# A change to a kernel

A Trainium2 kernel in raw Bass. Each change is traced through the code before it is run; then its result is given, and at the end why.

## The inputs

The reference program's inputs, by name, type and shape:

~~~text
L0_attn_x: float32 [2, 2048, 512]
L0_attn_norm_scale: float32 [512]
L0_attn_in_proj_w: float32 [512, 2312]
L0_attn_conv_weight: float32 [4, 1024]
L0_attn_conv_bias: float32 [1024]
L0_attn_A_log: float32 [8]
L0_attn_dt_bias: float32 [8]
L0_attn_D: float32 [1024]
L0_attn_out_proj_w: float32 [1024, 512]
L0_ffn_router_w: float32 [64, 512]
L0_ffn_router_bias: float32 [64]
L0_ffn_gate_w: float32 [64, 128, 512]
L0_ffn_up_w: float32 [64, 128, 512]
L0_ffn_down_w: float32 [64, 512, 128]
L0_ffn_sh_gate_w: float32 [2, 512, 512]
L0_ffn_sh_up_w: float32 [2, 512, 512]
L0_ffn_sh_down_w: float32 [2, 512, 512]
~~~

## The kernel

This version passes the check below. Parts that the changes do not touch are left out, as marked.

~~~python
from contextlib import ExitStack
import concourse.bass as bass
from concourse import mybir
ALU = mybir.AluOpType
ACT = mybir.ActivationFunctionType
F32 = mybir.dt.float32
F32R = mybir.dt.float32r
BF16 = mybir.dt.bfloat16
U32 = mybir.dt.uint32
AX_X = mybir.AxisListType.X
P = 128
BATCH, SEQ, D = 2, 2048, 512
T = BATCH * SEQ
KD = D // P
E, K, F, CAP = 64, 4, 128, 64
SLOTS = E * CAP
ROW = D + 2 * K + 1
R_WEIGHT, R_SLOT, R_TOKEN = D, D + K, D + 2 * K
FS = 1024
CF = FS // P
TILES = T // P
# ... lines 22 to 25 left out
BS = 256
NS = T // BS
TS = BS // P
UN = CF // 2
POS = 3 * UN
XB = 3
PIECE = 2048
SHW = 2 * KD * FS + CF * D
# ... lines 34 to 37 left out
EW = KD * 2 * F + D
# ... lines 39 to 46 left out
DI, NH, DS, CONV = 1024, 8, 128, 4
# ... lines 48 to 61 left out
LINE = 256
# ... lines 63 to 74 left out
class Region:
    def __init__(self, nc, tag, first):
        self.nc, self.tag, self.next = nc, tag, first
    def __call__(self, name, shape, dt=F32, like=None, past=0):
# ... lines 79 to 81 left out
        if like is not None:
            self.next += (like + past - self.next) % LINE
        at = self.next
        self.next += (size + 31) // 32 * 32
        return self.nc.alloc_sbuf_tensor_at(f"{self.tag}_{name}", shape, dt, offset=at)
class Phase:
    def __init__(self, nc):
        self.nc, self.taken = nc, []
    def __call__(self, name):
        self.taken.append(self.nc.alloc_semaphore(name=name))
        return self.taken[-1]
    def __enter__(self):
        return self
    def __exit__(self, *failure):
        if failure[0] is None:
            self.nc.clear_and_free_semaphores(self.taken)
            self.nc.all_engine_barrier()
def make_constants(nc, c, pool):
    built = c.built
    g = nc.gpsimd
    g.memset(c.ones[:], 1.0).then_inc(built, 1)
    g.memset(c.ident[:], 0.0).then_inc(built, 1)
    g.memset(c.neg_half[:], -0.5).then_inc(built, 1)
    g.memset(c.keep[:], 1.0).then_inc(built, 1)
    g.memset(c.cut[:], 0.0).then_inc(built, 1)
    g.memset(c.fold[:], 0.0).then_inc(built, 1)
    g.memset(c.picks[:], 0.0).then_inc(built, 1)
    pool.wait_ge(built, 7)
    g.memset(c.keep[:, NM // 2:NM // 2 + 1], 0.0).then_inc(built, 1)
    g.memset(c.cut[:, NM // 2:NM // 2 + 1], -1e30).then_inc(built, 1)
    g.affine_select(out=c.ident[:], in_=c.ident[:], compare_op=ALU.not_equal, fill=1.0, base=0,
                    pattern=[[-1, P]], channel_multiplier=1).then_inc(built, 1)
    g.affine_select(out=c.upto[:], in_=c.ones[:], compare_op=ALU.is_ge, fill=0.0, base=0,
                    pattern=[[1, P]], channel_multiplier=-1).then_inc(built, 1)
    g.affine_select(out=c.before[:], in_=c.ones[:], compare_op=ALU.is_ge, fill=0.0, base=-1,
                    pattern=[[1, P]], channel_multiplier=-1).then_inc(built, 1)
    g.affine_select(out=c.fold[:], in_=c.fold[:], compare_op=ALU.not_equal, fill=1.0, base=0,
                    pattern=[[-1, E]], channel_multiplier=1).then_inc(built, 1)
    g.affine_select(out=c.picks[:], in_=c.picks[:], compare_op=ALU.not_equal, fill=1.0, base=0,
                    pattern=[[-1, NH]], channel_multiplier=1).then_inc(built, 1)
    pool.wait_ge(built, 14)
    g.affine_select(out=c.fold[:], in_=c.fold[:], compare_op=ALU.not_equal, fill=1.0, base=-E,
                    pattern=[[-1, E]], channel_multiplier=1).then_inc(built, 1)
    g.affine_select(out=c.picks[:], in_=c.picks[:], compare_op=ALU.not_equal, fill=1.0, base=-LO_AT,
                    pattern=[[-1, NH]], channel_multiplier=1).then_inc(built, 1)
    g.iota(c.token_no[:], pattern=[[P, TILES]], base=1, channel_multiplier=1,
           allow_small_or_imprecise_dtypes=True).then_inc(built, 1)
    g.iota(c.slot_no[:], pattern=[[P, PAIRS]], base=0, channel_multiplier=1,
           allow_small_or_imprecise_dtypes=True).then_inc(built, 1)
    g.iota(c.spare_row[:], pattern=[[0, 1]], base=T, channel_multiplier=1,
           allow_small_or_imprecise_dtypes=True).then_inc(built, 1)
    g.tensor_copy(c.ones_bf[:], c.ones[:]).then_inc(built, 1)
    g.iota(c.expert_no[:], pattern=[[1, E]], base=0, channel_multiplier=0,
           allow_small_or_imprecise_dtypes=True).then_inc(built, 1)
    pool.wait_ge(built, c.BUILT)
def ffn(nc, tag, c, sems, src, acc, xg, turned, shw, routw, routb, ew, first_token, clear_slots, merge_all, prior=None):
    if prior is None:
        order, slot_of, late = [0, 1, 4, 2, 3, 5], [0, 1, 2, 0, 1, 2], {0: [4, 5]}
    else:
        order, slot_of, late = [0, 1, 2, 4, 3, 5], [0, 2, 0, 2, 0, 2], {0: [3], 1: [4], 2: [5]}
    src_r = src[0:T, :].rearrange("(b j p) d -> b p j d", p=P, j=TR)
    src_s = src[0:T, :].rearrange("(b j p) d -> b p j d", p=P, j=TS)
    acc_s = acc[0:T, :].rearrange("(b j p) d -> b p j d", p=P, j=TS)
    odd_s = acc[HALF:HALF + T, :].rearrange("(b j p) d -> b p j d", p=P, j=TS)
    xg_q = xg.rearrange("(q p) d -> q p d", p=P)
    with ExitStack() as ctx:
        def ps(name, shape, dt=F32):
            return ctx.enter_context(nc.psum_tensor(f"{name}_{tag}", shape, dt))
        f = Names()
        f.follow, f.sems = None, {}
        def sem(name):
            f.sems[name] = sems(name)
            return f.sems[name]
        sb = Region(nc, tag, c.first_byte)
        w_hi, w_lo = sb("w_hi", [P, SHW], F32R), sb("w_lo", [P, SHW], F32R)
        w_at, gap = c.first_byte, LINE - 64
        sb = Region(nc, tag, c.first_byte + SHARED_AT)
        hts_hi, hts_lo = [None, None], [None, None]
        hts_hi[0], hts_lo[0] = sb("hts_hi0", [P, KD, BS], F32R, w_at, gap), sb("hts_lo0", [P, KD, BS], F32R, w_at, gap)
        sb = Region(nc, tag, c.first_byte + HS_AT)
# ... lines 162 to 171 stand in the diff
        rbias, zeros = rt("rbias", [P, E]), rt("zeros", [P, ROW])
        xr = rt("xr", [P, TR, D])
        hr = [rt(f"hr{u}", [P, TR, ROW]) for u in range(HR)]
        htr_hi, htr_lo = rt("htr_hi", [P, 2, BR], F32R, w_at), rt("htr_lo", [P, 2, BR], F32R, w_at)
        logit_t = rt("logit_t", [P, BR])
        biased, expo = rt("biased", [P, TR, E]), rt("expo", [P, TR, E])
        top_logit = rt("top_logit", [P, TR])
        best, best_no = rt("best", [P, TR, 8]), rt("best_no", [P, TR, 8], U32)
        choice = rt("choice", [P, TR, K])
        onehot, picked = rt("onehot", [P, TR, K, E]), rt("picked", [P, TR, K, E])
        chosen = rt("chosen", [P, TR, E], BF16)
        chosen_before, chosen_sum = rt("chosen_before", [P, E], BF16), rt("chosen_sum", [P, E])
        place = rt("place", [P, TR, E])
        slot = rt("slot", [P, TR * K])
        weight, wsum = rt("weight", [P, TR, K]), rt("wsum", [P, TR])
        slot_now = [rt(f"slot_now{u}", [P, TR * K], U32) for u in range(HR)]
        ex = Region(nc, tag, c.first_byte + ROUTED_AT)
        rows = [ex(f"rows{u}", [P, ROW]) for u in range(EU)]
        w = [ex(f"ew{u}", [P, 2, EW]) for u in range(EU)]
        xt = ex("xt", [P, 2, KD, P])
        esilu, eprod, pt = ex("esilu", [P, 2, F]), ex("eprod", [P, 2, F]), ex("pt", [P, 2, P])
        f.pairs_end = ex.next
        y = [ex(f"y{u}", [P, D]) for u in range(EY)]
        spare2 = ex("spare2", [P, 1])
        taken, past, hit, weight_of = ex("taken", [P, 1]), ex("past", [P, 1]), ex("hit", [P, K]), ex("weight_of", [P, 1])
        half_w, row_no = ex("half_w", [P, PAIRS]), ex("row_no", [P, PAIRS], U32)
        p_shapes = {"p_gate": [P, 2, BS], "p_up": [P, 2, BS], "p_out": [P, TS, D], "p_ts": [P, 2, BS],
                    "p_x0": [P, D], "p_x1": [P, D], "p_x2": [P, D]}
        p_order = ("p_x1", "p_x2", "p_out", "p_up", "p_x0", "p_ts", "p_gate") if prior else tuple(p_shapes)
        banks = {name: ps(name, p_shapes[name]) for name in p_order}
        p_gate, p_up, p_out, p_ts, p_x0, p_x1, p_x2 = (banks[name] for name in p_shapes)
        p_logit = p_x2[:, 0:TR * E].rearrange("p (j e) -> p j e", e=E)
        p_count = p_x2[:, TR * E:2 * TR * E].rearrange("p (j e) -> p j e", e=E)
        piece_loaded = [sem(f"piece_loaded{i}") for i in range(3)]
        small_loaded, w_hi_done, w_lo_done, r_split = sem("small_loaded"), sem("w_hi_done"), sem("w_lo_done"), sem("r_split")
        zeros_set, slots_cleared, acc_cleared = sem("zeros_set"), sem("slots_cleared"), sem("acc_cleared")
        xs_loaded, x_stored = [sem(f"xs_loaded{u}") for u in range(XB)], sem("x_stored")
        late_loaded = sem("late_loaded")
        turned_stored, hts_loaded = [sem(f"turned_stored{u}") for u in range(2)], sem("hts_loaded")
        hs_mid, hs_ready, ts_full = sem("hs_mid"), sem("hs_ready"), sem("ts_full")
        hts_hi_ready, hts_ready = sem("hts_hi_ready"), sem("hts_ready")
        gate_full, up_full, silu_ready, prod_ready = sem("gate_full"), sem("up_full"), sem("silu_ready"), sem("prod_ready")
        act_hi_ready, act_ready, down_done, acc_ready = sem("act_hi_ready"), sem("act_ready"), sem("down_done"), sem("acc_ready")
        xr_loaded, xr_half, var_ready, mean_ready, rstd_ready, hr_ready = (
            sem("xr_loaded"), sem("xr_half"), sem("var_ready"), sem("mean_ready"), sem("rstd_ready"), sem("hr_ready"))
        tr_full, htr_hi_ready, htr_ready, lt_done = sem("tr_full"), sem("htr_hi_ready"), sem("htr_ready"), sem("lt_done")
        logit_t_ready, logits_full, shifted_ready, expo_ready = (
            sem("logit_t_ready"), sem("logits_full"), sem("shifted_ready"), sem("expo_ready"))
        chosen_ready, count_full, count_read, slot_ready, routed = (
            sem("chosen_ready"), sem("count_full"), sem("count_read"), sem("slot_ready"), sem("routed"))
        rows_sent = [sem(f"rows_sent{u}") for u in range(HR)]
        rows_loaded, w_loaded = [sem(f"rows_loaded{u}") for u in range(EU)], [sem(f"w_loaded{u}") for u in range(EU)]
        xt_full, xt_ready, gu_full, esilu_ready = sem("xt_full"), sem("xt_ready"), sem("gu_full"), sem("esilu_ready")
        weight_ready, row_no_ready, eprod_ready = sem("weight_ready"), sem("row_no_ready"), sem("eprod_ready")
        pt_full, pt_ready, y_full, y_ready = sem("pt_full"), sem("pt_ready"), sem("y_full"), sem("y_ready")
        added, merged, merged_near, last_read = sem("added"), sem("merged"), sem("merged_near"), sem("last_read")
        LAST_READ = 32 if merge_all else 16
        dve_step = sem("dve_step")
        wgu = lambda t: t[:, 0:2 * KD * FS].rearrange("p (n g k f) -> p n g k f", n=CF, g=2, k=KD)
        wd = lambda t: t[:, 2 * KD * FS:SHW].rearrange("p (c d) -> p c d", c=CF)
        r_raw = picked[:, 0, :, :]
        r_view = r_raw
        stage = [hr[1][:, :, :].rearrange("p j d -> p (j d)")[:, 0:PIECE],
                 xs[:, 1:3, :, :].rearrange("p b j d -> p (b j d)"),
                 hr[2][:, :, :].rearrange("p j d -> p (j d)")[:, 0:PIECE]]
        turned_in = lambda b, half: p_gate if b == 0 and half == 1 else p_ts
        norms = lambda at: at // TS + 1 if at < TR else at // TR + 2
        uses = lambda o: slot_of[:o + 1].count(slot_of[o])
        stored = lambda r: r - FROM_MEMORY[0] // 2 + 1 if 2 * r in FROM_MEMORY else 0
        own = lambda b: len([e for e in range(b + 1) if e not in FROM_MEMORY])
        loaded = lambda b: ((xs_loaded[b % XB], 16 * (b // XB + 1)) if b < LATE else
                            (late_loaded, 16 * (b - LATE + 1)))
        flat2 = lambda t: t.rearrange("p m t -> p (m t)")
        def begins(g):
            u, p = divmod(g, 3)
            q = 2 * (u - PAIR_UNIT) + (p == 2)
            return q if p != 1 and 0 <= q <= PAIRS else None
        def turns_rows(g):
            u, p = divmod(g, 3)
            q = 2 * (u - PAIR_UNIT) + p
# ... lines 252 to 271 left out
        def sync(sp):
# ... lines 273 to 291 left out
            def store_turned(r, k):
                if stored(r) > 0:
                    for i, (part, ready) in enumerate(((htr_hi, htr_hi_ready), (htr_lo, htr_ready))):
                        sp.wait_ge(ready, r * KD + k + 1)
                        sp.dma_start(turned[2 * r:2 * r + 2, :, i, k * BS:(k + 1) * BS].rearrange("b p t -> p b t"),
# ... lines 297 to 310 left out
            def load_first_rows(half):
                tiles = slice(half * TS, (half + 1) * TS)
                sp.dma_start(xr[:, tiles, :], src_r[0][:, tiles, :]).then_inc(xr_loaded if half else xr_half, 16)
# ... lines 314 to 382 left out
        def gpsimd(pool):
            g_ = nc.gpsimd
            def inv_std(r):
                for at, n in [(0, TS), (TS, TS)] if r == 0 else [(r * TR, TR)]:
                    pool.wait_ge(var_ready, norms(at))
                    g_.tensor_tensor(rstd[:, at:at + n], var_eps[:, at:at + n], c.neg_half[:, 0:n],
# ... lines 389 to 398 left out
            def clear_acc(i):
                first = (NR + 1) * BS
                n = (2 * HALF - first) // (CLEARS * P)
                at = first + i * n * P
                pool.dma_start(acc[at:at + n * P, :].rearrange("(p a) d -> p a d", p=P),
                               zeros[:, 0:D].unsqueeze(1).to_broadcast([P, n, D])).then_inc(acc_cleared, 16)
# ... lines 405 to 420 left out
            def program():
# ... lines 422 to 431 left out
                for b in range(1, NR + 1):
                    each = 4 if b == NR else 2
                    for u in range(UN):
                        for half, full in enumerate((gate_full, up_full)):
                            n = 2 * u + half
# ... lines 437 to 466 left out
                last = xs[:, (NS - 1) % XB, :, :]
                pool.dma_start(last, acc_s[NS - 1], accum_op=ALU.add).then_inc(last_read, 16)
                if merge_all:
                    merge((NS - 2) * BS, BS, merged_near)
# ... lines 471 to 473 left out
                    pool.dma_start(last, odd_s[NS - 1], accum_op=ALU.add).then_inc(last_read, 16)
# ... lines 475 to 486 left out
        def scalar(act):
            a = nc.scalar
            def split(o):
# ... lines 490 to 493 left out
                a.activation(w_hi[:, i * PIECE:(i + 1) * PIECE], stage[slot_of[o]], ACT.Copy).then_inc(w_hi_done, 1)
            def normed(b):
# ... lines 496 to 503 left out
                for j in range(TS):
                    at = b * TS + j
                    a.activation(hs[:, j, :], rows_of[:, j, :], ACT.Identity,
                                 bias=neg_mean[:, at:at + 1]).then_inc(hs_mid, 1)
                for j in range(TS):
                    at = b * TS + j
                    act.wait_ge(hs_mid, own(b) * TS - TS + j + 1)
                    a.activation(hs[:, j, :], hs[:, j, :], ACT.Identity,
                                 scale=rstd[:, at:at + 1]).then_inc(hs_ready, 1)
            def turned_s(b, half):
                act.wait_ge(ts_full, 2 * own(b) - 1 + half)
                a.activation(hts_hi[b % 2][:, 2 * half:2 * half + 2, :], turned_in(b, half)[:, :, :], ACT.Copy).then_inc(hts_hi_ready, 1)
# ... lines 516 to 520 left out
            def product_hi(i):
# ... lines 522 to 524 left out
                a.activation(act_hi[:, i % 2, :, :], prod[:, i % 2, :, :], ACT.Copy).then_inc(act_hi_ready, 1)
# ... lines 526 to 587 left out
                    for u in range(UN):
                        i, g = b * UN + u, b * POS + 3 * u
                        routes, turns = b < NR, b + 1 < NS and b + 1 not in FROM_MEMORY
                        gate_silu(i)
                        experts_at(g)
                        if routes and u == 0:
                            turned_r(b, 0)
                        if routes and u == 1:
                            turned_r(b, 2)
                        if b == 0:
                            for o in late.get(u, []):
                                split(o)
                        if turns and u == 2:
                            turned_s(b + 1, 0)
                        if turns and u == 3:
                            turned_s(b + 1, 1)
                        product_hi(i)
                        if begins(g) == PAIRS:
                            expert_out(PAIRS - 1)
                        experts_at(g + 1)
                        if routes and u == 0:
                            turned_r(b, 1)
                        if routes and u == 1:
                            turned_r(b, 3)
                        experts_at(g + 2)
                        if routes and u == 1:
                            turn_logits(b)
                        if turns and u == 1:
                            normed(b + 1)
                        if routes and u == 2:
                            exponents(b)
                        if f.follow and b == NS - 1:
                            f.follow.act.early(u)
            part = Names()
            part.early, part.program = early, program
            return part
        def tensor(pe):
            t = nc.tensor
            def three(out, l_hi, l_lo, r_hi_, r_lo_, first, last):
                t.matmul(out, l_hi, r_hi_, start=first, stop=False)
                t.matmul(out, l_hi, r_lo_, start=False, stop=False)
                return t.matmul(out, l_lo, r_hi_, start=False, stop=last)
            def turn_s(b, half):
                pe.wait_ge(hs_ready, own(b) * TS)
                if b > 0:
                    pe.wait_ge(hts_ready, 2 * own(b) - 2 + half)
                for kk in range(2):
                    k = 2 * half + kk
                    for j in range(TS):
                        mm = t.matmul(turned_in(b, half)[:, kk, j * P:(j + 1) * P], hs[:, j, k * P:(k + 1) * P], c.ident[:],
                                      is_transpose=True, start=True, stop=True)
                mm.then_inc(ts_full, 1)
            def gate_or_up(i, g, out, full, free):
                b, u = divmod(i, UN)
                if g == 0 and u == 0:
                    if b in FROM_MEMORY:
                        pe.wait_ge(hts_loaded, 32 * (b - FROM_MEMORY[0] + 1))
                    else:
                        pe.wait_ge(hts_ready, 2 * own(b))
                if g == 0 and b == 0:
                    pe.wait_ge(w_lo_done, order.index(u) + 1)
                wait(pe, free, i)
                for m in range(2):
                    n = 2 * u + m
                    if g == 0 and m == 1 and turns_product(3 * i) is not None:
                        turn_prod(turns_product(3 * i))
                    for k in range(KD):
                        mm = three(out[:, m, :], wgu(w_hi)[:, n, g, k, :], wgu(w_lo)[:, n, g, k, :],
                                   hts_hi[b % 2][:, k, :], hts_lo[b % 2][:, k, :], k == 0, k == KD - 1)
                mm.then_inc(full, 1)
            def down(i):
                b, u = divmod(i, UN)
                pe.wait_ge(act_ready, i + 1)
                if b == 0 and u % 2 == 0:
                    pe.wait_ge(w_lo_done, order.index(UN + u // 2) + 1)
                if u == 0:
                    wait(pe, acc_ready, b * TS)
                    if prior and b == 0:
                        pe.wait_ge(prior.y_read, NM * TM)
                for m in range(2):
# ... lines 668 to 675 stand in the diff
                pe.wait_ge(hr_ready, (r + 1) * TR)
                wait(pe, htr_ready, f)
                for j in range(TR):
                    mm = t.matmul(p_x0[:, j * P:(j + 1) * P], hr[r % HR][:, j, k * P:(k + 1) * P], c.ident[:],
                                  is_transpose=True, start=True, stop=True)
                mm.then_inc(tr_full, 1)
            def logits_turned(r, k):
                pe.wait_ge(htr_ready, r * KD + k + 1)
                if k == 0:
                    pe.wait_ge(r_split, 2)
                    wait(pe, logit_t_ready, r)
                    if prior and r == 0:
                        pe.wait_ge(prior.out_ready, NM * TM)
                for rhs in (htr_hi, htr_lo):
                    mm = t.matmul(p_x1[:], r_both[:, k, :, :].rearrange("p a e -> p (a e)"), rhs[:, k % 2, :],
                                  start=(k == 0 and rhs is htr_hi), stop=(k == KD - 1 and rhs is htr_lo))
                mm.then_inc(lt_done, 1)
            def logits(r):
                pe.wait_ge(logit_t_ready, r + 1)
                wait(pe, count_read, r)
                for j in range(TR):
                    mm = t.matmul(p_logit[:, j, :], logit_t[:, j * P:(j + 1) * P], c.fold[:], start=True, stop=True)
                mm.then_inc(logits_full, 1)
            def counts(r):
                pe.wait_ge(chosen_ready, r + 1)
                wait(pe, count_read, r)
                for j in range(TR):
                    t.matmul(p_count[:, j, :], c.ones_bf[:], chosen_before[:], start=True, stop=False)
                    for i in range(j):
                        t.matmul(p_count[:, j, :], c.ones_bf[:], chosen[:, i, :], start=False, stop=False)
                    mm = t.matmul(p_count[:, j, :], c.before[:], chosen[:, j, :], start=False, stop=True)
                mm.then_inc(count_full, 1)
            def turn_rows(q):
                pe.wait_ge(rows_loaded[q % EU], 16 * (q // EU + 1))
                wait(pe, xt_ready, q)
                for k in range(KD):
                    mm = t.matmul(p_x0[:, k * P:(k + 1) * P], rows[q % EU][:, k * P:(k + 1) * P], c.ident[:],
                                  is_transpose=True, start=True, stop=True)
                mm.then_inc(xt_full, 1)
            def expert_gate_up(q):
                pe.wait_ge(xt_ready, q + 1)
                pe.wait_ge(w_loaded[q % EU], 16 * (q // EU + 1))
                wait(pe, eprod_ready, q)
                wait(pe, pt_ready, q)
                for k in range(KD):
                    for e in range(2):
                        mm = t.matmul(p_x1[e * CAP:(e + 1) * CAP, 0:2 * F], xt[:, q % 2, k, e * CAP:(e + 1) * CAP],
                                      w[q % EU][:, e, k * 2 * F:(k + 1) * 2 * F], start=(k == 0), stop=(k == KD - 1))
                mm.then_inc(gu_full, 1)
            def turn_prod(q):
                pe.wait_ge(eprod_ready, q + 1)
                wait(pe, pt_ready, q)
                t.matmul(p_x1[:, 2 * F:2 * F + P], eprod[:, q % 2, :], c.ident[:],
                         is_transpose=True, start=True, stop=True).then_inc(pt_full, 1)
            def expert_down(q):
                pe.wait_ge(pt_ready, q + 1)
                wait(pe, y_ready, q)
                for e in range(2):
                    half = slice(e * CAP, (e + 1) * CAP)
                    mm = t.matmul(p_x2[half, :], pt[:, q % 2, half], w[q % EU][:, e, KD * 2 * F:EW], start=True, stop=True)
                mm.then_inc(y_full, 1)
            def experts_at(g):
                q = begins(g)
                if q is not None and q < PAIRS:
                    expert_gate_up(q)
                if q:
                    expert_down(q - 1)
                q = turns_product(g)
                if q is not None and g % 3:
                    turn_prod(q)
                q = turns_rows(g)
                if q is not None:
                    turn_rows(q)
            def early(step):
                if step == 0:
                    pe.wait_ge(prior.ab_free, NM * prior.JOBS)
                    turn_s(0, 0)
                    turn_s(0, 1)
                if step == 1:
                    gate_or_up(0, 0, p_gate, gate_full, silu_ready)
# ... lines 756 to 801 left out
        def vector(dve):
# ... lines 803 to 808 left out
            def split(o):
                cols = slice(order[o] * PIECE, (order[o] + 1) * PIECE)
                dve.wait_ge(w_hi_done, o + 1)
                v.tensor_tensor(w_lo[:, cols], stage[slot_of[o]], w_hi[:, cols].bitcast(F32), ALU.subtract).then_inc(w_lo_done, 1)
# ... lines 813 to 819 left out
            def norm_first(half):
                dve.wait_ge(xr_loaded if half else xr_half, 16)
                norm_tiles(0, range(half * TS, (half + 1) * TS))
            def norm_tiles(r, js):
                tiles = slice(r * TR + js[0], r * TR + js[-1] + 1)
# ... lines 825 to 830 left out
                v.tensor_scalar(var_eps[:, tiles], mv[:, tiles, 1], LN_EPS, None, ALU.add).then_inc(var_ready, 1)
                v.tensor_scalar(neg_mean[:, tiles], mv[:, tiles, 0], -1.0, None, ALU.mult).then_inc(mean_ready, 1)
            def norm_apply(r):
# ... lines 834 to 836 left out
                for j in range(TR):
                    at = r * TR + j
                    v.tensor_scalar(hr[u][:, j, 0:D], xr[:, j, :], mv[:, at, 0:1], rstd[:, at:at + 1],
# ... lines 840 to 894 left out
            def turned_s(b, half):
                dve.wait_ge(hts_hi_ready, 2 * own(b) - 1 + half)
                v.tensor_tensor(hts_lo[b % 2][:, 2 * half:2 * half + 2, :], turned_in(b, half)[:, :, :],
                                hts_hi[b % 2][:, 2 * half:2 * half + 2, :].bitcast(F32), ALU.subtract).then_inc(hts_ready, 1)
# ... lines 899 to 902 left out
            def product_lo(i):
                dve.wait_ge(prod_ready, i + 1)
                dve.wait_ge(act_hi_ready, i + 1)
                v.tensor_tensor(act_lo[:, i % 2, :, :], prod[:, i % 2, :, :], act_hi[:, i % 2, :, :].bitcast(F32),
                                ALU.subtract).then_inc(act_ready, 1)
            def finish(b):
# ... lines 909 to 912 left out
                for j in range(TS):
                    v.scalar_tensor_tensor(xs[:, b % XB, j, :], p_out[:, j, :], 0.5, xs[:, b % XB, j, :],
# ... lines 915 to 1019 left out
            return part
        f.sp, f.pool, f.act, f.pe, f.dve = (
            sync(nc.sync), gpsimd(nc.gpsimd), scalar(nc.scalar), tensor(nc.tensor), vector(nc.vector))
        f.up_full, f.down_done, f.acc_ready, f.added, f.ts_full, f.act_hi_ready, f.y_full = (
            up_full, down_done, acc_ready, added, ts_full, act_hi_ready, y_full)
        f.TURNED = 2 * own(NS - 1)
        f.BEFORE_LAST_ADDED, f.ALL_ADDED = block_added[NS - 2], ALL_ADDED
        return f
def mamba(nc, c, s, src, dst, ins, prior):
    src_b = src[0:T, :].rearrange("(b j p) d -> b p j d", p=P, j=TM)
    odd_b = src[HALF:HALF + T, :].rearrange("(b j p) d -> b p j d", p=P, j=TM)
    dst_b = dst.rearrange("(b j p) d -> b p j d", p=P, j=TM)
    DT0, B0, C0, SSM0, GATE0 = 0, NH, NH + DS, NH + 2 * DS, NH + 2 * DS + DI
    OUTC = 1024
    IN_PIECES, OUT_PIECES = len(IN_WIDTHS), CI * D // OUTC
    N_PIECES = IN_PIECES + OUT_PIECES
    B_PIECES = (PROJ - SPLIT_COL) // (2 * P)
    STAGES = 4
    SLOT_OF = [0, 1, 2, 3, 0, 1, 2, 3, 2, 0, 1, 0, 1, 0]
    UPFRONT = IN_PIECES - 1
    SSM_PIECE, GATE_PIECE = 2, 2 + CI // 2
    HALO = CONV - 1
    CLEARED = len([name for name in prior.sems if name not in OWN])
    JOBS = 5 + 2 * CI
    J_DT, J_C, J_B, J_TOK, J_CUM = 0, 1, 2, 3, 6
    J_SSM = [4, 5, 7, 8, 9, 10, 11, 12]
    J_GATE = list(range(13, 21))
    IN_X, IN_Y = [J_GATE[2], J_GATE[3]], [None, J_GATE[4]]
    RING = [job for job in range(JOBS) if job not in IN_X + IN_Y]
    with ExitStack() as ctx:
        def ps(name, shape, dt=F32):
            return ctx.enter_context(nc.psum_tensor(f"m_{name}", shape, dt))
        def sem(name):
            return s(f"m_{name}")
        sb = Region(nc, "m", c.first_byte + ROUTED_AT)
        w_at, gap = c.first_byte, LINE - 64
        wi_a = (sb("wi_a_hi", [P, KD, SPLIT_COL - NH], F32R, w_at), sb("wi_a_lo", [P, KD, SPLIT_COL - NH], F32R, w_at))
        w_dt = sb("w_dt", [P, KD, CR], F32R)
        h, bt = sb("h", [P, TM, D]), sb("bt", [P, BM])
        ht_hi, ht_lo = sb("ht_hi", [P, KD, BM], F32R, w_at, gap), sb("ht_lo", [P, KD, BM], F32R, w_at, gap)
        sb.next += (w_at - sb.next) % LINE
        both, x = Region(nc, "m", sb.next), [None] * XM
        stage = [sb("stage0", [P, KD * 2 * P]), sb("stage1", [P, KD * 2 * P])]
        y_hi, y_lo = [both("y_hi0", [P, CI, P], F32R)], [both("y_lo0", [P, CI, P], F32R)]
        nscale, convw, convb, dskip = sb("nscale", [P, KD]), sb("convw", [P, CI, CONV]), sb("convb", [P, CI]), sb("dskip", [P, CI])
        dtb, a_neg = sb("dtb", [P, NH]), sb("a_neg", [P, NH])
        assert sb.next <= prior.pairs_end
        x[0], ct = sb("x0", [P, TM, D]), sb("ct", [P, BM])
        early = sb.next
        dtt = sb("dtt", [P, BM])
        cum_t = Region(nc, "m", early)("cum_t", [NH, BM])
        tok = sb("tok", [P, TM * P + TM * NH])
        btok = tok[:, 0:TM * P].rearrange("p (j n) -> p j n", j=TM)
        dtraw = tok[:, TM * P:]
        dtv, nabs, dt = sb("dtv", [P, TM, NH]), sb("nabs", [P, TM, NH]), sb("dt", [P, TM, NH])
        stats, mv = sb("stats", [P, TM, 6]), sb("mv", [P, TM, 2])
        var2, inv2 = sb("var2", [P, 2, TM]), sb("inv2", [P, 2, TM])
        one_inv, mean_inv = sb("one_inv", [P, TM]), sb("mean_inv", [P, TM])
        cum_rows = sb("cum_rows", [P, BM], F32R)
        cb = sb("cb", [P, TM, P])
        cum = sb("cum", [P, 2, TM, NH])
        pick = sb("pick", [P, NH], F32R)
        to_end, etot = sb("to_end", [P, TM, NH]), sb("etot", [P, TM, NH])
        state_dec = sb("state_dec", [P, NH, HP])
        sb = Region(nc, "m", c.first_byte)
        wi_b_hi = sb("wi_b_hi", [P, B_PIECES, KD, 2 * P], F32R)
        wo_hi = sb("wo_hi", [P, CI, D], F32R)
        both = Region(nc, "m", sb.next)
        gate = sb("gate", [P, CI, BM])
        y_hi.append(both("y_hi1", [P, CI, P], F32R))
        y_lo.append(both("y_lo1", [P, CI, P], F32R))
        wi_b = wi_b_hi, sb("wi_b_lo", [P, B_PIECES, KD, 2 * P], F32R)
        wo_lo = sb("wo_lo", [P, CI, D], F32R)
        xt = sb("xt", [P, CI, BM])
        sb = Region(nc, "m", c.first_byte + SHARED_AT)
        both = Region(nc, "m", sb.next)
        ssm = sb("ssm", [P, CI, HALO + BM])
        stage += [both("stage2", [P, KD * 2 * P]), both("stage3", [P, KD * 2 * P])]
        sb = Region(nc, "m", c.first_byte + HS_AT)
        x[2], x[1] = sb("x2", [P, TM, D]), sb("x1", [P, TM, D])
# ... lines 1100 to 1105 stand in the diff
        la_wide = sb("la", [P, (TM - 1) * NH + P])
        la = la_wide[:, 0:TM * NH].rearrange("p (j h) -> p j h", j=TM)
        assert sb.next <= c.first_byte + ROUTED_AT
        def wi(first, n):
            if first == DT0:
                return w_dt[:, :, 0:NH], w_dt[:, :, LO_AT:CR]
            if first < SPLIT_COL:
                return [part[:, :, first - NH:first - NH + n] for part in wi_a]
            i, at = divmod(first - SPLIT_COL, 2 * P)
            return [part[:, i, :, at:at + n] for part in wi_b]
        p_x, p_y, p_cr, p_ab = (ps(name, [P, 2, 512]) for name in ("p_x", "p_y", "p_cr", "p_ab"))
        def ab_of(job):
            for bank, jobs in ((p_x, IN_X), (p_y, IN_Y)):
                if job in jobs:
                    return bank[:, jobs.index(job), :]
            return p_ab[:, RING.index(job) % 2, :]
        heads = lambda t: t[:, :, :].rearrange("p b (h q) -> p (b h) q", q=P)
        wide = lambda t: t[:, :, :].rearrange("p b (h q) -> p (b h) q", q=BM)
        HH = NH // 2
        flat = lambda t: t[:, :, :].rearrange("p a b -> p (a b)")
        piece_loaded = [sem(f"piece_loaded{i}") for i in range(STAGES)]
        small_loaded, w_hi_done, w_lo_done = sem("small_loaded"), sem("w_hi_done"), sem("w_lo_done")
        a_exp, set_up, gap_set = sem("a_exp"), sem("set_up"), sem("gap_set")
        x_loaded, x_stored = [sem(f"x_loaded{u}") for u in range(XM)], [sem(f"x_stored{u}") for u in range(XM)]
        x_added, odd_loaded = [sem(f"x_added{u}") for u in range(XM)], sem("odd_loaded")
        var_ready, inv_ready, h_ready = sem("var_ready"), sem("inv_ready"), sem("h_ready")
        t_full, ht_hi_ready, ht_ready = sem("t_full"), sem("ht_hi_ready"), sem("ht_ready")
        ab_full, ab_free, cb_full, cb_ready = sem("ab_full"), sem("ab_free"), sem("cb_full"), sem("cb_ready")
        nabs_ready, soft_ready, la_ready = sem("nabs_ready"), sem("soft_ready"), sem("la_ready")
        soft_exp, dtt_set = sem("soft_exp"), sem("dtt_set")
        pick_ready, cum_t_ready, cum_hi_ready, cum_lo_ready = (
            sem("pick_ready"), sem("cum_t_ready"), sem("cum_hi_ready"), sem("cum_lo_ready"))
        to_end_ready, ends_ready, etot_ready = sem("to_end_ready"), sem("ends_ready"), sem("etot_ready")
        cr_full, cdec_exp, cdec_ready = sem("cr_full"), sem("cdec_exp"), sem("cdec_ready")
        diff_ready, decay_exp, decay_ready = sem("diff_ready"), sem("decay_exp"), sem("decay_ready")
        tap_ready, conv_ready, halo_ready, xt_ready, gate_ready = (
            sem("tap_ready"), sem("conv_ready"), sem("halo_ready"), sem("xt_ready"), sem("gate_ready"))
        xtr_full, xdt_half, xdt_ready, xs_ready = sem("xtr_full"), sem("xdt_half"), sem("xdt_ready"), sem("xs_ready")
        y_full, y_read, y_gated, y_hi_ready, y_ready = (
            sem("y_full"), sem("y_read"), sem("y_gated"), sem("y_hi_ready"), sem("y_ready"))
        s_full, state_dec_ready, state_ready = sem("s_full"), sem("state_dec_ready"), sem("state_ready")
        out_full, out_ready, cleared = sem("out_full"), sem("out_ready"), sem("cleared")
        dve_step = sem("dve_step")
        def piece(i):
            at = stage[SLOT_OF[i]]
            if i < IN_PIECES:
                first, n = sum(IN_WIDTHS[:i]), IN_WIDTHS[i]
                hi, lo = wi(first, n)
                return ins["winp"][:, KD * first:KD * (first + n)], KD * n, [
                    (at[:, k * n:(k + 1) * n], hi[:, k, :], lo[:, k, :], nscale[:, k:k + 1]) for k in range(KD)]
            cols = slice((i - IN_PIECES) * OUTC, (i - IN_PIECES + 1) * OUTC)
            return ins["wout"][:, cols], OUTC, [(at[:, 0:OUTC], flat(wo_hi)[:, cols], flat(wo_lo)[:, cols], None)]
        def uses(i):
            return SLOT_OF[:i + 1].count(SLOT_OF[i])
        phase = Names()
        def sync(sp):
            def load_piece(i):
                if i == 2:
                    sp.wait_ge(prior.up_full, (NS - 1) * UN)
                if uses(i) > 1:
                    sp.wait_ge(w_lo_done, max(e for e in range(i) if SLOT_OF[e] == SLOT_OF[i]) + 1)
                w, cols, _ = piece(i)
                sp.dma_start(stage[SLOT_OF[i]][:, 0:cols], w).then_inc(piece_loaded[SLOT_OF[i]], 16)
            def early():
                sp.wait_ge(prior.y_full, PAIRS)
                for name, part in (("nscale", nscale[:]), ("convw", flat(convw)), ("convb", convb[:]),
                                   ("dskip", dskip[:])):
                    sp.dma_start(part, ins[name]).then_inc(small_loaded, 16)
                sp.dma_start(dtb[:], ins["dtb"].to_broadcast([P, NH])).then_inc(small_loaded, 16)
                sp.dma_start(a_neg[:], ins["alog"].to_broadcast([P, NH])).then_inc(small_loaded, 16)
                for i in range(STAGES):
                    load_piece(i)
                sp.wait_ge(prior.added, prior.ALL_ADDED)
                sp.dma_start(x[0][:], src_b[0]).then_inc(x_loaded[0], 16)
                sp.dma_start(h[:], odd_b[0]).then_inc(odd_loaded, 16)
                for i in range(STAGES, N_PIECES):
                    load_piece(i)
            def program():
                sp.dma_start(x[1][:], src_b[1]).then_inc(x_loaded[1], 16)
                sp.wait_ge(prior.ts_full, prior.TURNED)
# ... lines 1186 to 1262 left out
        def scalar(act):
            a = nc.scalar
            def split(i):
                act.wait_ge(piece_loaded[SLOT_OF[i]], 16 * uses(i))
                for at, hi, _, scale in piece(i)[2]:
                    ins_ = a.activation(hi, at, ACT.Identity if scale is not None else ACT.Copy,
# ... lines 1269 to 1275 left out
            def copy_job(n, job, out, rows=P):
                act.wait_ge(ab_full, n * JOBS + job + 1)
                cols = out.free_size()
                part = ab_of(job)[0:rows, 0:cols]
# ... lines 1280 to 1289 left out
            def tokens_out(n):
                wait(act, s_full, n * TM)
                copy_job(n, J_TOK, tok[:, :])
# ... lines 1293 to 1421 left out
        def tensor(pe):
            t = nc.tensor
            def three(out, l_hi, l_lo, r_hi_, r_lo_, first, last):
                t.matmul(out, l_hi, r_hi_, start=first, stop=False)
                t.matmul(out, l_hi, r_lo_, start=False, stop=False)
                return t.matmul(out, l_lo, r_hi_, start=False, stop=last)
# ... lines 1428 to 1458 left out
            def project(n, job, col):
# ... lines 1460 to 1462 left out
                hi, lo = wi(col, P)
                for k in range(KD):
                    mm = three(out, hi[:, k, :], lo[:, k, :],
# ... lines 1466 to 1487 left out
            def b_by_c(n):
# ... lines 1489 to 1491 left out
                for j in range(TM):
                    tokens = slice(j * P, (j + 1) * P)
# ... lines 1494 to 1547 left out
            def out_product(n, j):
# ... lines 1549 to 1553 left out
                for m in range(CI):
                    mm = three(p_x[:, j, :], y_hi[j][:, m, :], y_lo[j][:, m, :], wo_hi[:, m, :], wo_lo[:, m, :],
# ... lines 1556 to 1609 left out
        def vector(dve):
# ... lines 1611 to 1616 left out
            def split(i):
                dve.wait_ge(w_hi_done, i + 1)
                for at, hi, lo, scale in piece(i)[2]:
                    if scale is not None:
                        ins_ = v.scalar_tensor_tensor(lo, at, scale, hi.bitcast(F32), ALU.mult, ALU.subtract)
                    else:
                        ins_ = v.tensor_tensor(lo, at, hi.bitcast(F32), ALU.subtract)
# ... lines 1624 to 1708 left out
            def times_dt(n, j):
# ... lines 1710 to 1714 left out
                parts = [slice(0, NH // 2), slice(NH // 2, NH)] if j == 0 else [slice(0, NH)]
# ... lines 1716 to 1721 left out
            def skip_part(n, j):
                tokens = slice(j * P, (j + 1) * P)
# ... lines 1724 to 1728 left out
            def gated(n, j):
                tokens = slice(j * P, (j + 1) * P)
# ... lines 1731 to 1842 left out
def build(nc, ins, out):
    with ExitStack() as ctx:
        def sb(name, shape, dt=F32):
            return ctx.enter_context(nc.sbuf_tensor(name, shape, dt))
        c = Names()
        c.ones, c.ident, c.upto = sb("ones", [P, P]), sb("ident", [P, P]), sb("upto", [P, P])
        c.before, c.ones_bf = sb("before", [P, P], BF16), sb("ones_bf", [P, P], BF16)
        c.expert_no, c.neg_half = sb("expert_no", [P, E]), sb("neg_half", [P, 8])
        c.keep, c.cut = sb("keep", [P, NM + 1]), sb("cut", [P, NM])
        c.fold, c.token_no = sb("fold", [P, E]), sb("token_no", [P, TILES])
# ... lines 1853 to 1855 left out
        after_ffn = nc.dram_tensor("after_ffn", (2 * HALF, D), F32).ap()
        after_mamba = nc.dram_tensor("after_mamba", (T, D), F32).ap()
        turned = nc.dram_tensor("turned_rows", (NS, P, 2, KD * BS), F32).ap()
# ... lines 1859 to 1891 left out
def layouts(np, inputs):
# ... lines 1893 to 1895 left out
    gate = g["L0_ffn_sh_gate_w"].reshape(FS, D).T
    up = g["L0_ffn_sh_up_w"].reshape(FS, D).T
    gate_up = np.stack([w.reshape(KD, P, CF, P).transpose(1, 2, 0, 3) for w in (gate, up)], axis=2).reshape(P, -1)
    down = g["L0_ffn_sh_down_w"].transpose(0, 2, 1).reshape(FS, D)
# ... lines 1900 to 1908 left out
    arrays = {
        "x": g["L0_attn_x"].reshape(T, D),
        "shw": np.concatenate([gate_up, by_slice(down, CF)], axis=1),
# ... lines 1912 to 1924 left out
def kernel(**inputs):
# ... lines 1926 to 1932 left out
    out = nc.dram_tensor("out", (2 * HALF, D), F32, kind="ExternalOutput").ap()
    build(nc, ins, out)
    result = run_bass_kernel_spmd(nc, [arrays], core_ids=[0])
    return result.results[0]["out"][0:T].reshape(BATCH, SEQ, D)
~~~

## The check

Each version is built for the chip and then run in the instruction-level simulator with its race detector on. The run must end, and the outputs must be finite and agree with the reference within bounds. A version can fail by a data race, a semaphore race, a deadlock, NaN or inf, wrong values, a read of memory that it has not written, or a refusal by the build. The simulator fills memory that was never written with NaN and refuses most reads of bytes that still belong to an earlier tile.

## Change 1, to the kernel above

~~~diff
--- before.py
+++ after.py
@@ -162,10 +162,11 @@
         hs = sb("hs", [P, TS, D])
         xs = sb("xs", [P, XB, TS, D])
         hts_hi[1], hts_lo[1] = sb("hts_hi1", [P, KD, BS], F32R, w_at, gap), sb("hts_lo1", [P, KD, BS], F32R, w_at, gap)
-        act_hi, act_lo = sb("act_hi", [P, 2, 2, BS], F32R, w_at), sb("act_lo", [P, 2, 2, BS], F32R, w_at)
+        var_eps = sb("var_eps", [P, TILES])
+        act_hi, act_lo = sb("act_hi", [P, 2, 2, BS], F32R, w_at, LINE // 4), sb("act_lo", [P, 2, 2, BS], F32R, w_at, LINE // 4)
         silu, prod = sb("silu", [P, 2, 2, BS]), sb("prod", [P, 2, 2, BS])
         mv = sb("mv", [P, TILES, 2])
-        var_eps, rstd, neg_mean = sb("var_eps", [P, TILES]), sb("rstd", [P, TILES]), sb("neg_mean", [P, TILES])
+        rstd, neg_mean = sb("rstd", [P, TILES]), sb("neg_mean", [P, TILES])
         stats = sb("stats", [P, TR, 6])
         rt = Region(nc, tag, c.first_byte + ROUTED_AT)
         r_both = rt("r_both", [P, KD, 2, E], F32R, w_at)
@@ -668,8 +669,16 @@
                     n = 2 * u + m
                     for j in range(TS):
                         tok = slice(j * P, (j + 1) * P)
-                        mm = three(p_out[:, j, :], act_hi[:, i % 2, m, tok], act_lo[:, i % 2, m, tok],
-                                   wd(w_hi)[:, n, :], wd(w_lo)[:, n, :], n == 0, n == CF - 1)
+                        hi, lo = act_hi[:, i % 2, m, tok], act_lo[:, i % 2, m, tok]
+                        if n == 0:
+                            t.matmul(p_out[:, j, :], hi, wd(w_hi)[:, n, :], start=True, stop=False)
+                        for half in range(2):
+                            cols = slice(half * (D // 2), (half + 1) * (D // 2))
+                            out, last = p_out[:, j, cols], n == CF - 1 and half == 1
+                            if n > 0:
+                                t.matmul(out, hi, wd(w_hi)[:, n, cols], start=False, stop=False)
+                            t.matmul(out, hi, wd(w_lo)[:, n, cols], start=False, stop=False)
+                            mm = t.matmul(out, lo, wd(w_hi)[:, n, cols], start=False, stop=last)
                 mm.then_inc(down_done, 1)
             def turn_r(r, k):
                 f = r * KD + k
@@ -1100,6 +1109,7 @@
         cdec_both = sb("cdec", [P, TM, NH, P])
         decay_both = sb("decay", [P, TM, NH, P])
         cdec, decay = [cdec_both[:, j, :, :] for j in range(TM)], [decay_both[:, j, :, :] for j in range(TM)]
+        sb.next += 4 * TILES
         xdt_both = sb("xdt", [P, TM, NH, HP])
         xdt = [xdt_both[:, j, :, :] for j in range(TM)]
         xs, state = sb("xs", [P, NH, HP]), sb("state", [P, NH, HP])
~~~

### Trace

1. The hunks in order.
   - ffn layout at `HS_AT`: `var_eps` moves from behind `mv` to in front of `act_hi`, and `act_hi`/`act_lo` take `past = LINE // 4` = 64.
   - `rstd, neg_mean` keep their place after `mv`, without `var_eps` between.
   - `down(i)`: the two later products of `three`, and the first one too when n > 0, are issued on 256-column halves of `p_out[:, j, :]`. `down_done` stays on the last `mm`.
   - mamba layout: `sb.next += 4 * TILES` moves `xdt`, `xs`, `state` and `la` by 128 bytes.

2. ffn bytes, relative to `HS_AT`.
   - `hs` is 2*512*4 = 4096 and `xs` is 3*4096 = 12288, so `hts_hi[1]` starts at 16384 plus a pad q set by the alignment. `HS_AT` is among the left-out lines, so q is not known.
   - `hts_hi[1]` and `hts_lo[1]` are 4096 each and stand at `w_at` + 192 modulo 256. They end at 24576+q, again residue 192.
   - Before, `act_hi` skipped 64 bytes to residue 0, at 24640+q.
   - Now `var_eps` takes 32*4 = 128 bytes from 24576+q to 24704+q. That is residue 64, which is what `past` = 64 asks for, so the skip is 0 and `act_hi` is at 24704+q.
   - `act_lo` follows at 28800+q with the same residue and no skip.

3. Does the ffn region grow?
   - `silu` is 32896+q, `prod` 36992+q, `mv` 41088+q (256 bytes), `rstd` 41344+q, `neg_mean` 41472+q, `stats` 41600+q. The end is 41696+q.
   - The old end was 24640+q + 16384 + 256 + 384 + 96 = 41760+q. The region is 64 bytes shorter, so the routed region behind it is not reached.
   - Every start is a multiple of 4 bytes past the old one, which meets the element alignment of F32 and F32R.

4. mamba bytes from the same base.
   - `x2` and `x1` are 4096 each, `cdec` and `decay` 8192 each, ending at 24576.
   - The gap is 24576 to 24704. Then come `xdt` to 32896, `xs` to 36992, `state` to 41088, and `la` of (8+128)*4 = 544 bytes to 41632.
   - `assert sb.next <= c.first_byte + ROUTED_AT`: the ffn buffers ended at 41760+q before and had to stay below the routed region, so 41632 fits.

5. Does the shift bring a buffer of one phase onto a live buffer of the other, where phases overlap through `early`?
   - With q = 0 the new starts coincide: `act_hi`/`act_lo` with `xdt`, `silu` with `xs`, `prod` with `state`, `mv` with `la`, and `var_eps` lies in the unused gap.
   - In the old layout `silu` ended at 36928, 64 bytes inside the old `state`. `prod` ended at 41024, 64 bytes inside the old `la`. Those straddles disappear.
   - The early `gate_or_up(0, 0, p_gate, ...)` of the following ffn writes its result to `p_gate` in PSUM, not to `silu`. `silu` now meets only `xs`, a smaller set than before.

6. New pairs at the tail.
   - Old `la` reached 41504 and so covered `mv`, `var_eps` and `rstd` for tiles 0 to 23. New `la` reaches 41632 and covers `mv`, all of `rstd`, all of `neg_mean` and, with q = 0, the first 32 bytes of `stats`.
   - First direction: can mamba write `la` while the ffn's ACT still reads `rstd` tile 31 or `neg_mean`? The last readers are the `a.activation(hs...)` lines in `normed` of the last block, whose `hs_ready` is waited on by PE before it increments `ts_full`. The visible mamba code waits `prior.ts_full` for `TURNED` before later work. The lines that write `la` and their waits are left out, so this pair stays unproved.
   - Also, if mamba's data columns of `la` were ordered behind the old `prod` tail, that order comes after the last `normed`. It holds for the first 64 bytes only.
   - Second direction: the following ffn writes `stats`, then `mv`, in one `norm_tiles` on DVE. `mv` of tile 0 already lay inside old `la`, so a wait ahead of `norm_tiles` covers `stats` as well. A wait placed between the two would not; that line is not printed.

7. Is `var_eps` written before it is read? `v.tensor_scalar(var_eps[:, tiles], ...)` then increments `var_ready`, and Pool waits `var_ready >= norms(at)` before `g_.tensor_tensor(rstd...)`. The name and the waits are unchanged. With q = 0 no mamba write touches the gap. With q > 0 the first mamba overlap would be q bytes of `xdt`, which the printed lines do not settle.

8. `down`, i = 0 (b = 0, u = 0), m = 0, n = 0, j = 0.
   - A full 512-column matmul runs with `start=True` on `p_out[:, 0, :]`, 2048 bytes, one bank. The Trainium skill's PSUM page says this clears the bank's bits and sets them for the written columns.
   - For half 0, columns 0:256: hi*lo, then lo*hi, both `start=False`, so both add. Half 1, columns 256:512, does the same. The sum equals `three`'s.
   - Would a half with its own `start` wipe the other? No half has `start=True`, so that closes.

9. Middle and last trips.
   - n = 1: three matmuls per half, six in all, each with `start=False`, on columns whose bits are set.
   - n = 7 (u = 3, m = 1): the same, with `stop` only on half 1's last matmul. Half 0 of the bank never gets a stop of its own. The PSUM page says `last_mm` acts as 0x0 with no observable effect, and the stop does land in the same bank after all half 0 writes. Values are right.
   - j = 1 uses the second bank in the same way. At i = 4 (b = 1, n = 0) `start=True` reopens the bank, after `wait(pe, acc_ready, b * TS)` at u = 0.

10. Shapes and signals.
    - lhsT is [128,128]. The moving slices `wd(...)[:, n, cols]` are [128,256] and match the output [128,256]; both operands are F32R.
    - The final `mm` is j = 1, half 1, lo*hi. The tensor engine page states that matmuls complete in program order, so `down_done` covers all 256-column writes of both halves.
    - The waits on `act_ready`, `w_lo_done`, `acc_ready` and `prior.y_read` still precede the first matmul. No semaphore count changes: one `down_done` per i.

11. Weighing. The arithmetic of `down` closes and the space closes. The riskiest new accesses are `rstd`/`neg_mean`/`stats` against mamba's `la`. Their order rests partly on unprinted waits, though neighbouring buffers in the same region had the same crossing before. The new starts line up like with like, and no printed line shows an unordered pair. The forecast is a pass. The `ts_full` wait after `hs_ready` stands on SP and is not shown to cover the riskiest reads against the writes of `la`, and a data race is the remaining alternative.

Verdict before the run: it passes the check (chance of passing: 77 in 100).

### Result

The version passed the check. It also gave the right result on a Trainium2 chip.

## Why change 1 passed

A near version failed with a data race:

~~~text
RaceCondition: Single-core race (core 0)
WRITE(m_xdt_169) without proper synchronization with prior op READ(b_var_eps_181) which is Pool instruction #339, but this WRITE is only synchronized with Pool instructions through #335.
Prior Instruction I-2283 :  PL TensorTensor wait:S[var_ready]>=1 out=[dt.float32@b_rstd_187_set:[[32, 128], [1, 2]]] in=[dt.float32@b_var_eps_181_set:[[32, 128], [1, 2]], dt.float32@neg_half_set:[[8, 128], [1, 2]]] op=AluOpType.pow  update:S[rstd_ready]++1
[cut]
~~~

From that version to this one:

~~~diff
--- before.py
+++ after.py
@@ -1110,4 +1110,5 @@
         decay_both = sb("decay", [P, TM, NH, P])
         cdec, decay = [cdec_both[:, j, :, :] for j in range(TM)], [decay_both[:, j, :, :] for j in range(TM)]
+        sb.next += 4 * TILES
         xdt_both = sb("xdt", [P, TM, NH, HP])
         xdt = [xdt_both[:, j, :, :] for j in range(TM)]
~~~

The main hazard is mamba's write of `xdt` over the following ffn's `var_eps`. That ffn's Pool work starts while mamba is still running.

From `HS_AT`, `hts_lo[1]` ends at 24576+q, where q is the unprinted alignment pad, so `var_eps` holds 24576+q to 24704+q. Without the added line mamba's `xdt` starts at 4096+4096+8192+8192 = 24576, on top of it. The near version differs only by lacking `sb.next += 4 * TILES`. Its message names WRITE `m_xdt_169` against the Pool read of `b_var_eps_181` (#339), with the write synchronized only through #335. The line adds 4*32 = 128 bytes, so `xdt` starts at 24704. With q = 0 the two only touch at their ends. With a small q above 0 the last q bytes of `var_eps`, which belong to late tiles, would still lie under `xdt`. The clean run does not tell these cases apart, but in both the raced bytes of tiles 0 and 1 are out of the way.

Before the change `var_eps` stood at 41280+q, clear of `xdt`. With q = 0 it lay under `la`, whose ordering lines are left out.

The rule comes from the message: a byte that one engine reads and another overwrites needs a wait covering its last reader. Here the raced bytes no longer overlap, which removes the need for them.

The split `down` is also sound. One full-width `start=True` write opens each bank, and every half adds with `start=False`. The PSUM page gives `last_mm` no effect, and matmuls complete in order before `down_done`.

The trace in hindsight. Steps 5 and 7 decided it: "`var_eps` lies in the unused gap". The recounted bytes agree.

Step 3 is false in "Every start is a multiple of 4 bytes past the old one": `act_hi` to `mv` move 64 bytes up, but `rstd`, `neg_mean` and `stats` move 64 bytes down and `var_eps` moves 16704 bytes down. All moves are multiples of 4, so its conclusion on alignment stands.

Step 11 weighs `rstd`/`neg_mean`/`stats` against `la` and leaves out what the gap prevents: the near run shows that without it `xdt` races with `var_eps`. "The `ts_full` wait" would not help there, because mamba's `prior.ts_full` wait concerns the earlier ffn, while the raced read belongs to tag `b`, the following one. Step 7 notes that with q = 0 no mamba write touches the gap, but does not say that the added line is what keeps `xdt` off `var_eps`.

Steps 5, 6 and 7 rest on an unprinted q, and step 6 also on left-out `la` and `norm_tiles` lines. The pass settles their pairs for the simulator's race detector, but does not fix q. The chip run gave right values.

To carry over. When a buffer moves inside memory that overlapping phases share, compute its byte range against the other phase's layout in both directions, and check that any later overwrite waits for its last reader or that a gap keeps the ranges apart.
